# A change to a kernel

A Trainium2 kernel in raw Bass. Each change is traced through the code before it is run; then its result is given, and at the end why.

## The inputs

From the reference program:

~~~python
kernel_name = 'mk_hybrid_d1_jaxref_r4_9f74d3'
~~~

The reference program's inputs, by name, type and shape:

~~~text
L0_attn_a_x: float32 [4, 1024, 256]
L0_attn_a_Wq: float32 [256, 256]
L0_attn_a_bq: float32 [256]
L0_attn_a_Wk: float32 [256, 256]
L0_attn_a_bk: float32 [256]
L0_attn_a_Wv: float32 [256, 256]
L0_attn_a_bv: float32 [256]
L0_attn_a_Wo: float32 [256, 256]
L0_attn_a_bo: float32 [256]
L0_attn_b_Wqkv: float32 [256, 768]
L0_attn_b_bqkv: float32 [768]
L0_attn_b_Wout: float32 [256, 256]
L0_attn_b_bout: float32 [256]
L0_ffn_router_w: float32 [16, 256]
L0_ffn_router_b: float32 [16]
L0_ffn_w1: float32 [16, 256, 1024]
L0_ffn_b1: float32 [16, 1024]
L0_ffn_w2: float32 [16, 1024, 256]
L0_ffn_b2: float32 [16, 256]
~~~

## The kernel

This version passes the check below. Parts that the changes do not touch are left out, as marked.

~~~python
from contextlib import ExitStack
import concourse.bass as bass
import numpy as np
from concourse import mybir
F32 = mybir.dt.float32
BF16 = mybir.dt.bfloat16
F32R = mybir.dt.float32r
I32 = mybir.dt.int32
ALU = mybir.AluOpType
ACT = mybir.ActivationFunctionType
AX_X = mybir.AxisListType.X
AX_XY = mybir.AxisListType.XY
P = 128
LN_EPS = 1e-5
DEN_EPS = 1e-6
C_IDENT = 0
C_CAUSAL = 128
C_HEAD8 = 256
C_BLOCK = 264
C_KEEP = 536
C_STRICT = 568
C_IOTA = 696
C_EYE7 = 712
C_TRASH = 904
C_WIDTH = 968
def constants(batch_tiles, tiles):
    c = np.zeros((P, C_WIDTH), np.float32)
    p = np.arange(P)[:, None]
# ... lines 29 to 40 left out
def at_least(eng, sem, count):
    if isinstance(count, int) and count <= 0:
        return
    eng.wait_ge(sem, count)
def pipeline(eng, tiles, depth, turn_tiles, step, loop=True):
    def peeled(its):
        for it in its:
            step(it, it % turn_tiles, it // turn_tiles, lambda lag, it=it: 0 <= it - lag < tiles)
    if not loop:
        peeled(range(tiles + depth))
        return
    peeled(range(turn_tiles))
    with eng.Fori(1, tiles // turn_tiles) as turn:
        for u in range(turn_tiles):
            step(turn_tiles * turn + u, u, turn, lambda lag: True)
    peeled(range(tiles, tiles + depth))
class Buffers:
    def __init__(self, nc, stack):
        self.nc, self.stack = nc, stack
    def sb(self, name, shape, dt=F32):
        return self.stack.enter_context(self.nc.sbuf_tensor(name, shape, dt))
    def ps(self, name, shape=(P, 512), dt=F32):
        return self.stack.enter_context(self.nc.psum_tensor(name, list(shape), dt))
    def sem(self, name):
        return self.stack.enter_context(self.nc.semaphore(name))
class Shared:
    def __init__(self, buffers):
        self.buffers, self.made = buffers, {}
    def sem(self, name):
        if name not in self.made:
            self.made[name] = self.buffers.sem(name)
        return self.made[name]
def linear_attention(nc, core, x_in, wqkT, wvT, woT, bqk, bv, bo, rwT, rb):
    x, xn_all, cst, NT = core.x, core.xn, core.cst, core.NT
    NH, DH = 16, 16
    KD = 2
    LX, LA, LB, LC, LD, LE = 0, 1, 2, 3, 4, 5
    GT, NG = core.GT, NT // core.GT
    DONE = (GT - 1 + LE) % GT
    with ExitStack() as stack:
        B = Buffers(nc, stack)
# ... lines 82 to 84 left out
        routing = Routing(core, B, "a_", 0)
# ... lines 86 to 111 left out
        xr = B.sb("a_xr", [P, 2, 256])
# ... lines 113 to 115 left out
        loaded = B.sem("a_loaded")
# ... lines 117 to 147 left out
        xr_kept = B.sem("a_xr_kept")
# ... lines 149 to 153 left out
        N_LOADS = 9
        with nc.Block() as block:
            @block.sync
            def _(sp):
                def tokens(b):
                    sp.dma_start(x[:, 8 * b:8 * b + 8, :],
                                 x_in[1024 * b:1024 * b + 1024, :].rearrange("(t p) d -> p t d", p=P)).then_inc(x_here, 16)
                tokens(0)
                sp.dma_start(cst[:, :], core.cst_dram).then_inc(loaded, 16)
                for dst, src in ((wqk, wqkT), (wv, wvT), (wo, woT), (rw, rwT)):
                    sp.dma_start(dst[:, :, :], src.rearrange("(k p) n -> p k n", p=P)).then_inc(loaded, 16)
                sp.dma_start(bias_qk[:, :], bqk.rearrange("(g p) -> p g", p=P), allow_slow_non_contiguous=True).then_inc(loaded, 16)
                for dst, src, width in ((bias_v, bv, 256), (bias_o, bo, 256), (bias_r, rb, 16)):
                    sp.dma_start(dst[:, :], src[None, :].to_broadcast([P, width])).then_inc(loaded, 16)
                sp.wait_ge(x_here, 16)
                for b in range(1, 4):
                    tokens(b)
                sp.wait_ge(zero_made, 1)
                slots = core.NE * core.CAP
                sp.dma_start(core.slots_dram[0:slots, :].rearrange("(p a b) d -> p a (b d)", p=P, b=10),
                             zero[:, :].unsqueeze(1).to_broadcast([P, slots // P // 10, 2560])).then_inc(core.zeroed, 16)
            @block.gpsimd
            def _(pool):
                pool.memset(zero[:, :], 0.0).then_inc(zero_made, 1)
                pool.memset(core.minus_half[:, :], -0.5).then_inc(made, 1)
                pool.memset(state[:, :, :], 0.0).then_inc(made, 1)
                pool.memset(vaug[:, :, :, :], 1.0).then_inc(made, 1)
                pool.wait_ge(made, 3)
                pool.wait_ge(loaded, 16 * N_LOADS)
                FROM = GT + DONE + 3
                def step(it, u, turn, live):
                    par = u % 2
                    if live(LX):
                        i = it
                        at_least(pool, ln_chain, 3 * i + 3)
                        pool.tensor_tensor(rstd[:, par:par + 1], mv[:, par, 1:2], core.minus_half[:, :], ALU.pow).then_inc(ln_rstd, 1)
                    if live(LA):
                        i = it - LA
                        q = (par + LA) % 2
                        at_least(pool, phi_ready, i + 1)
                        at_least(pool, s_psum, 4 * (i - 1))
                        for half in range(2):
                            ins = pool.tensor_tensor(
                                qbd[:, q, half, :, :],
                                phi[:, q, half:half + 1, :].to_broadcast([P, 8, P]),
                                cst[:, C_HEAD8:C_HEAD8 + 8].unsqueeze(2).to_broadcast([P, 8, P]), ALU.mult)
                        ins.then_inc(qbd_ready, 1)
                    if live(LC):
                        i = it - LC
                        q = (par + LC) % 2
                        at_least(pool, x_chain, 5 * i + 5)
                        pool.tensor_tensor(rstd2[:, q:q + 1], mv2[:, q, 1:2], core.minus_half[:, :], ALU.pow).then_inc(r_rstd, 1)
                    if live(LC):
                        i = it - LC
                        q = (par + LC) % 2
                        at_least(pool, xr_ready, i + 1)
                        pool.tensor_copy(xn_all[:, i, :], xr[:, q, :]).then_inc(xr_kept, 1)
                    k = it - FROM
                    if k >= 0:
                        if k == 0:
                            pool.wait_ge(core.zeroed, 16)
                        pool.wait_ge(xr_kept, k + 1)
                        routing.scatter(pool, k)
                pipeline(pool, NT, LE, GT, step, loop=False)
                for i in range(NT + LE - FROM, NT):
                    pool.wait_ge(xr_kept, i + 1)
                    routing.scatter(pool, i)
                routing.wait_scattered(pool)
            @block.scalar
            def _(act):
                act.wait_ge(loaded, 16 * N_LOADS)
                def step(it, u, turn, live):
                    par = u % 2
                    if live(LA):
                        i, q = it - LA, (par + LA) % 2
                        at_least(act, xlnT_psum, i + 1)
                        at_least(act, v_psum, i - 1)
                        act.activation(xlnT[:, q, :, :], b_t[:, 0:256].rearrange("p (k t) -> p k t", k=KD), ACT.Copy).then_inc(xlnT_ready, 1)
                    if live(LC):
                        i = it - LC
                        at_least(act, oT_psum, i + 1)
                        at_least(act, y_psum, i)
                        act.activation(oT[:, :, :], b_c[:, 0:256].rearrange("p (k t) -> p k t", k=KD), ACT.Copy).then_inc(oT_ready, 1)
                    if live(LA):
                        i, q = it - LA, (par + LA) % 2
                        at_least(act, qk_psum, i + 1)
                        at_least(act, phi_ready, i - 1)
                        for g in range(4):
                            act.activation(er[:, q, 0, g, :], b_qk[:, P * g:P * g + P], ACT.Exp, bias=bias_qk[:, g:g + 1])
                        for g in range(4):
                            ins = act.activation(er[:, q, 1, g, :], b_qk[:, P * g:P * g + P], ACT.Relu, bias=bias_qk[:, g:g + 1])
                        ins.then_inc(er_ready, 1)
                    if live(LD):
                        i = it - LD
                        at_least(act, xrT_psum, i + 1)
                        at_least(act, logits_psum, i)
                        act.activation(xrT[:, :, :], b_t[:, 256:512].rearrange("p (k t) -> p k t", k=KD), ACT.Copy).then_inc(xrT_ready, 1)
                    if live(LB):
                        i = it - LB
                        at_least(act, k_psum, i + 1)
                        at_least(act, st_psum, i)
                        act.activation(ktok[:, :], b_v[:, 256:512], ACT.Copy).then_inc(ktok_ready, 1)
                    if u == DONE + 2 and live(LE + GT + 1):
                        routing.exponentials(act, turn - 1)
                pipeline(act, NT, LE, GT, step)
                routing.exponentials(act, NG - 1)
            @block.tensor
            def _(pe):
                pe.wait_ge(loaded, 16 * N_LOADS)
                pe.wait_ge(made, 3)
                def scores(it, par, live, g):
                    if live(LB):
                        i, q, half = it - LB, (par + LB) % 2, g // 2
                        if g == 0:
                            at_least(pe, phi_ready, i + 1)
                            at_least(pe, qbd_ready, i + 1)
                        at_least(pe, s_ready, 4 * i + g - 1)
                        pe.matmul(b_s[g % 2][:, :], phi[:, q, 2 + half, :],
                                  qbd[:, q, half, 4 * (g % 2):4 * (g % 2) + 4, :],
                                  start=True, stop=True).then_inc(s_psum, 1)
# ... lines 274 to 373 left out
            def _(dve):
                dve.wait_ge(loaded, 16 * N_LOADS)
                dve.wait_ge(made, 3)
                routing.prepare(dve)
                def variance(src, st, m, chain, done):
                    dve.memset(tick[:, 0:1], 0.0)
                    dve.bn_stats(st, src).then_inc(chain, 1)
                    at_least(dve, chain, done + 1)
                    dve.memset(tick[:, 1:2], 0.0)
                    dve.bn_aggr(m, st).then_inc(chain, 1)
                    at_least(dve, chain, done + 2)
                    dve.tensor_scalar(m[:, 1:2], m[:, 1:2], LN_EPS, None, ALU.add).then_inc(chain, 1)
                def mask(it, live, g):
                    if live(LB):
                        i = it - LB
                        at_least(dve, s_psum, 4 * i + g + 1)
                        at_least(dve, o_psum, i)
                        dve.tensor_tensor(sc[:, 4 * g:4 * g + 4, :],
                                          b_s[g % 2][:, :].rearrange("p (h t) -> p h t", h=4),
                                          cst[:, C_CAUSAL:C_CAUSAL + P].unsqueeze(1).to_broadcast([P, 4, P]),
                                          ALU.mult).then_inc(s_ready, 1)
                counts = b_st[:, 288:512]
                def route(k, u, turn, live):
                    if u == DONE and k >= 4 and live(LE + GT - 1):
                        routing.vector(dve, turn - 1, routing.CHOOSE[k - 4])
                    if u == DONE + 1 and k < 4 and live(LE + GT):
                        routing.vector(dve, turn - 1, routing.CHOOSE[8 + k])
                    if u == DONE + 2 and k >= 4 and live(LE + GT + 1):
                        routing.vector(dve, turn - 1, routing.PLACE[k - 4])
                    if u == DONE + 3 and k < 10 and live(LE + GT + 2):
                        routing.vector(dve, turn - 1, routing.PLACE[8 + k])
                def step(it, u, turn, live):
# ... lines 406 to 458 left out
                    if live(LB):
                        i, q = it - LB, (par + LB) % 2
                        at_least(dve, o_psum, i + 1)
                        ops = b_o[:, 0:272].rearrange("p (h e) -> p h e", h=NH)
                        dve.tensor_scalar(den[:, :], ops[:, :, DH], DEN_EPS, None, ALU.max).then_inc(o_chain, 1)
                        at_least(dve, o_chain, 2 * i + 1)
                        dve.reciprocal(rec[:, :], den[:, :]).then_inc(o_chain, 1)
# ... lines 466 to 492 left out
class Routing:
    CHOOSE = range(1, 13)
    TAKE_COUNTS = range(13, 15)
    PLACE = range(15, 33)
    STEPS = 32
    def __init__(self, core, buffers, name, call):
        B, NT, NE, GT = buffers, core.NT, core.NE, core.GT
        self.core, self.first = core, NT // GT * call
# ... lines 501 to 510 left out
        self.which = B.sb(name + "r_which", [P, 2, GT])
# ... lines 512 to 515 left out
        self.gap = B.sb(name + "r_gap", [P, 2, GT])
        self.total = B.sb(name + "r_total", [P, GT])
        self.scatter_at = B.sb(name + "r_scatter_at", [P, 2, NT], I32)
        sem = core.shared.sem
        self.chain = sem("r_chain")
        self.chosen = sem("r_chosen")
        self.exp_ready = sem("r_exp_ready")
        self.counts_psum = sem("r_counts_psum")
        self.slots_ready = sem("r_slots_ready")
        self.scattered = sem("r_scattered")
    def prepare(self, dve):
        dve.tensor_copy(self.strict[:, :], self.core.cst[:, C_STRICT:C_STRICT + P])
        dve.memset(self.ones[:, :], 1.0)
        dve.memset(self.hot_pad[:, :], 0.0)
        dve.memset(self.base[:, :], 0.0)
    def vector(self, dve, g, n, at=None):
        core = self.core
        NE, GT, NT, CAP = core.NE, core.GT, core.NT, core.CAP
        SLOTS = NE * CAP
        wide = [P, GT, NE]
        tiles = bass.ds(g * GT, GT)
        iota = core.cst[:, C_IOTA:C_IOTA + NE].unsqueeze(1).to_broadcast(wide)
        trash = core.cst[:, C_TRASH:C_TRASH + 2 * NT].rearrange("p (r t) -> p r t", r=2)[:, :, tiles]
        key, eq, rest, hot, which, top = self.key, self.eq, self.rest, self.hot, self.which, self.top
        pos, kept, gate, gap, total, where = self.pos, self.kept, self.gate, self.gap, self.total, self.where
        if n > 1:
            dve.wait_ge(self.chain, self.STEPS * (g + self.first) + n - 1)
        if n <= 11:
            r, part = (0, n) if n <= 6 else (1, n - 6)
# ... lines 545 to 559 left out
        elif n == 13:
            dve.wait_ge(self.counts_psum, g + self.first + 1)
            ins = dve.tensor_tensor(key[:, :, :], at[:, 0:NE * GT].rearrange("p (t e) -> p t e", e=NE),
                                    self.base[:, :].unsqueeze(1).to_broadcast(wide), ALU.add)
# ... lines 564 to 579 left out
        elif n == 24:
            dve.tensor_scalar(self.scatter_at[:, :, tiles], where[:, :, :], float(SLOTS), None, ALU.add).then_inc(self.slots_ready, 1)
            ins = dve.scalar_tensor_tensor(core.gather_at[:, :, tiles], pos[:, :, :], float(SLOTS), kept[:, :, :], ALU.add, ALU.mult)
        elif n == 25:
            dve.wait_ge(self.exp_ready, g + self.first + 1)
            ins = dve.tensor_scalar(total[:, :], gap[:, 1, :], 1.0, None, ALU.add)
        elif n == 26:
# ... lines 587 to 600 left out
        if n == 12:
            dve.wait_ge(self.chain, self.STEPS * (g + self.first) + n)
            dve.tensor_tensor(gap[:, 0, :], top[:, 1, :], top[:, 0, :], ALU.subtract).then_inc(self.chosen, 1)
    def exponentials(self, act, g):
        act.wait_ge(self.chosen, g + self.first + 1)
        act.activation(self.gap[:, 1, :], self.gap[:, 0, :], ACT.Exp).then_inc(self.exp_ready, 1)
    def count(self, pe, g, at):
        NE, GT = self.core.NE, self.core.GT
        width = NE * (GT + 1)
        pe.wait_ge(self.chosen, g + self.first + 1)
        pe.matmul(at[:, 0:width], self.strict[:, :], self.hot_pad[:, NE * GT:NE * GT + width], start=True, stop=False)
        for back in range(1, GT + 1):
            ins = pe.matmul(at[:, 0:width], self.ones[:, :], self.hot_pad[:, NE * (GT - back):NE * (GT - back) + width],
                            start=False, stop=(back == GT))
        ins.then_inc(self.counts_psum, 1)
    def wait_counts_taken(self, pe, g):
        pe.wait_ge(self.chain, self.STEPS * (g + self.first) + 14)
    def scatter(self, pool, i):
        core = self.core
        pool.wait_ge(self.slots_ready, i // core.GT + self.first + 1)
        for r in range(2):
            pool.indirect_dma_start(
                out=core.slots_dram[:, :], out_offset=bass.IndirectOffsetOnAxis(ap=self.scatter_at[:, r, i:i + 1], axis=0),
                in_=core.xn[:, i, :], in_offset=None).then_inc(self.scattered, 16)
    def wait_scattered(self, pool):
        core = self.core
        pool.wait_ge(self.scattered, 16 * 2 * core.GT * (self.first + core.NT // core.GT))
def experts(nc, core, w1, b1, w2, b2, name, call):
    NE, CAP = core.NE, core.CAP
    D, F = w1.shape[1], w1.shape[2]
    KD, KF, TS = D // P, F // P, CAP // P
    HALF = CAP // 2
    LT, LM = 0, 1
    BEFORE = NE * call
    with ExitStack() as stack:
        B = Buffers(nc, stack)
        w1b = B.sb(name + "e_w1", [P, KD, F])
        w1_high = B.sb(name + "e_w1_high", [P, KD, F], F32R)
        w1_low = B.sb(name + "e_w1_low", [P, KD, F], F32R)
        w2b = B.sb(name + "e_w2", [P, KF, D])
        w2_high = B.sb(name + "e_w2_high", [P, KF, D], F32R)
        w2_low = B.sb(name + "e_w2_low", [P, KF, D], F32R)
        b1b = B.sb(name + "e_b1", [P, 2, KF])
        b2b = B.sb(name + "e_b2", [P, 2, D])
        tok = B.sb(name + "e_tok", [P, 2, TS, D])
        tokT_high = B.sb(name + "e_tokT_high", [P, 2, KD, CAP], F32R)
        tokT_low = B.sb(name + "e_tokT_low", [P, 2, KD, CAP], F32R)
        RING = 4
        h = B.sb(name + "e_h", [P, RING, CAP])
        hT_high = B.sb(name + "e_hT_high", [P, KF, CAP], F32R)
        hT_low = B.sb(name + "e_hT_low", [P, KF, CAP], F32R)
        y = B.sb(name + "e_y", [P, 2, TS, D])
        psum, bank = core.psum, core.bank
        w1_loaded = core.shared.sem("e_w1_loaded")
        w2_loaded = core.shared.sem("e_w2_loaded")
        b2_loaded = [core.shared.sem(f"e_b2_loaded{u}") for u in range(2)]
        tok_loaded = [core.shared.sem(f"e_tok_loaded{u}") for u in range(2)]
        w1_halved = core.shared.sem("e_w1_halved")
        w1_split = core.shared.sem("e_w1_split")
        w2_halved = core.shared.sem("e_w2_halved")
        w2_split = core.shared.sem("e_w2_split")
# ... lines 662 to 672 left out
        T_AFTER = [1, 3, 5]
        T_GROUPS = [(6, [(0, 0, 4)]), (7, [(1, 0, 4)]), (6, [(0, 4, TS - 4), (1, 4, TS - 4)])]
        def turns(eng, depth, step):
            first = 4
            for it in range(first):
                step(it, it % 2, it // 2, lambda lag, it=it: 0 <= it - lag < NE)
            with eng.Fori(first // 2, NE // 2) as turn:
                for u in range(2):
                    step(2 * turn + u, u, turn, lambda lag: True)
            for it in range(NE, NE + depth):
                step(it, it % 2, it // 2, lambda lag, it=it: 0 <= it - lag < NE)
        with nc.Block() as block:
            @block.sync
            def _(sp):
                def step(it, u, turn, live):
                    if live(0):
                        e, g = it, it + BEFORE
                        at_least(sp, tokT_psum, 3 * (g - 1))
                        sp.dma_start(tok[:, u, :, :], core.slots_dram[bass.ds(e * CAP, CAP), :].rearrange("(p t) d -> p t d", t=TS)).then_inc(tok_loaded[u], 16)
                        at_least(sp, w1_split, g)
                        sp.dma_start(w1b[:, :, :], w1[bass.ds(e, 1), :, :].rearrange("o (k p) f -> p (o k) f", p=P)).then_inc(w1_loaded, 16)
                        sp.dma_start(b1b[:, u, :], b1[bass.ds(e, 1), :, :].rearrange("o p c -> (o p) c")).then_inc(w1_loaded, 16)
                        at_least(sp, y_ready, TS * (g - 1))
                        sp.dma_start(b2b[:, u, :], b2[bass.ds(e, 1), :].to_broadcast([P, D])).then_inc(b2_loaded[u], 16)
                        at_least(sp, w2_split, g)
                        sp.dma_start(w2b[:, :, :], w2[bass.ds(e, 1), :, :].rearrange("o (c p) d -> p (o c) d", p=P)).then_inc(w2_loaded, 16)
                    if live(2):
                        e, g = it - 2, it - 2 + BEFORE
                        at_least(sp, y_ready, TS * (g + 1))
                        sp.dma_start(core.expert_out[bass.ds(e * CAP, CAP), :].rearrange("(p t) d -> p t d", t=TS), y[:, u, :, :]).then_inc(y_stored[u], 16)
                turns(sp, 2, step)
                for u in range(2):
                    sp.wait_ge(y_stored[u], 16 * (NE // 2) * (call + 1))
            @block.gpsimd
            def _(pool):
                def step(it, u, turn, live):
                    e, g = it, it + BEFORE
                    pool.wait_ge(w1_halved, g + 1)
                    pool.tensor_tensor(w1_low[:, :, :], w1b[:, :, :], w1_high[:, :, :].bitcast(F32), ALU.subtract).then_inc(w1_split, 1)
                    pool.wait_ge(w2_halved, g + 1)
                    pool.tensor_tensor(w2_low[:, :, :], w2b[:, :, :], w2_high[:, :, :].bitcast(F32), ALU.subtract).then_inc(w2_split, 1)
                turns(pool, 0, step)
            @block.tensor
            def _(pe):
                def transposes(g, u, turn, n):
                    b, runs = T_GROUPS[n]
                    if n == 0:
                        pe.wait_ge(tok_loaded[u], 16 * ((turn + BEFORE // 2) + 1))
                    at_least(pe, tokT_ready, 3 * g + n - 1 if n != 1 else 3 * g - 1)
                    at = 0
                    for k, t0, m in runs:
                        for t in range(t0, t0 + m):
                            ins = pe.transpose(bank[b][:, at:at + P], tok[:, u, t, P * k:P * k + P], ident)
                            at += P
                    ins.then_inc(tokT_psum, 1)
                def step(it, u, turn, live):
                    if not live(LM):
                        for n in range(3):
                            transposes(it + BEFORE, u, turn, n)
                        return
                    e, g, v = it - LM, it - LM + BEFORE, 1 - u
                    pe.wait_ge(w1_split, g + 1)
                    pe.wait_ge(tokT_ready, 3 * (g + 1))
                    for c in range(KF):
                        at_least(pe, h_made, KF * g + c - 1)
                        f = slice(P * c, P * c + P)
                        for half in range(2):
                            s = slice(HALF * half, HALF * half + HALF)
                            for k in range(KD):
                                out = bank[2 * (c % 2) + half][:, 0:HALF]
                                high, low = w1_high[:, k, f], w1_low[:, k, f]
                                pe.matmul(out, high, tokT_high[:, v, k, s], start=(k == 0), stop=False)
                                pe.matmul(out, high, tokT_low[:, v, k, s], start=False, stop=False)
                                ins = pe.matmul(out, low, tokT_high[:, v, k, s], start=False, stop=(k == KD - 1))
                        ins.then_inc(h_psum, 1)
                        if live(LT) and c in T_AFTER:
                            transposes(it + BEFORE, u, turn, T_AFTER.index(c))
                    pe.wait_ge(w2_split, g + 1)
                    def product(t, chunks):
                        s = slice(P * t, P * t + P)
                        for c in chunks:
                            if t == 0 or c == KF - 1:
                                pe.wait_ge(h_split, KF * g + c + 1)
                            out = bank[4 + t % 2][:, 0:D]
                            high, low = hT_high[:, c, s], hT_low[:, c, s]
                            pe.matmul(out, high, w2_high[:, c, :], start=(c == 0), stop=False)
                            pe.matmul(out, high, w2_low[:, c, :], start=False, stop=False)
                            ins = pe.matmul(out, low, w2_high[:, c, :], start=False, stop=(c == KF - 1))
                        return ins
                    at_least(pe, y_ready, TS * g)
                    for t in range(2):
                        product(t, range(KF - 1))
                    for t in range(2):
                        product(t, [KF - 1]).then_inc(y_psum, 1)
                    for t in range(2, TS):
                        at_least(pe, y_ready, TS * g + t - 1)
                        product(t, range(KF)).then_inc(y_psum, 1)
                turns(pe, 1, step)
            @block.scalar
            def _(act):
                def step(it, u, turn, live):
                    if live(LM):
                        e, g, v = it - LM, it - LM + BEFORE, 1 - u
                        act.wait_ge(w2_loaded, 16 * (g + 1))
                        at_least(act, y_psum, TS * g)
                        act.activation(w2_high[:, :, :], w2b[:, :, :], ACT.Copy).then_inc(w2_halved, 1)
                        for c in range(KF + 1):
                            if c < KF:
                                act.wait_ge(h_psum, KF * g + c + 1)
                                at_least(act, h_split, KF * g + c - RING + 1)
                                act.activation(h[:, c % RING, :].rearrange("p (a b) -> p a b", a=2), psum[:, 2 * (c % 2):2 * (c % 2) + 2, 0:HALF],
                                               ACT.Gelu, bias=b1b[:, v, c:c + 1]).then_inc(h_made, 1)
                            if c >= 1:
                                act.wait_ge(h_made, KF * g + c)
                                act.activation(hT_high[:, c - 1, :], h[:, (c - 1) % RING, :], ACT.Copy).then_inc(h_high, 1)
                    if live(0):
                        e, g = it, it + BEFORE
                        act.wait_ge(w1_loaded, 32 * (g + 1))
                        at_least(act, h_psum, KF * g)
                        act.activation(w1_high[:, :, :], w1b[:, :, :], ACT.Copy).then_inc(w1_halved, 1)
                turns(act, 1, step)
            @block.vector
            def _(dve):
                def transposed(g, u, n):
                    b, runs = T_GROUPS[n]
                    dve.wait_ge(tokT_psum, 3 * g + n + 1)
                    k0, t0, m = runs[0]
                    if len(runs) == 1:
                        at, src = (slice(None), u, k0, slice(P * t0, P * (t0 + m))), bank[b][:, 0:P * m]
                    else:
                        at = (slice(None), u, slice(None), slice(P * t0, P * (t0 + m)))
                        src = bank[b][:, 0:KD * P * m].rearrange("p (k s) -> p k s", k=KD)
                    dve.tensor_copy(tokT_high[at], src).then_inc(tokT_chain, 1)
                    dve.wait_ge(tokT_chain, 3 * g + n + 1)
                    dve.tensor_tensor(tokT_low[at], src, tokT_high[at].bitcast(F32), ALU.subtract).then_inc(tokT_ready, 1)
                def step(it, u, turn, live):
                    if not live(LM):
                        for n in range(3):
                            transposed(it + BEFORE, u, n)
                    else:
                        e, g = it - LM, it - LM + BEFORE
                        for c in range(KF):
                            dve.wait_ge(h_high, KF * g + c + 1)
                            dve.tensor_tensor(hT_low[:, c, :], h[:, c % RING, :], hT_high[:, c, :].bitcast(F32), ALU.subtract).then_inc(h_split, 1)
                            if live(LT) and c in T_AFTER:
                                transposed(it + BEFORE, u, T_AFTER.index(c))
                    if live(LM):
                        e, g, v = it - LM, it - LM + BEFORE, 1 - u
                        before = turn - 1 if u == 0 else turn
                        at_least(dve, y_stored[v], 16 * (before + BEFORE // 2))
                        dve.wait_ge(b2_loaded[v], 16 * (before + 1 + BEFORE // 2))
                        for t in range(TS):
                            dve.wait_ge(y_psum, TS * g + t + 1)
                            dve.tensor_tensor(y[:, v, t, :], bank[4 + t % 2][:, 0:D], b2b[:, v, :], ALU.add).then_inc(y_ready, 1)
                turns(dve, 1, step)
class Gathered:
    RING = 4
    def __init__(self, core, buffers, name, call):
        self.core, self.turns, self.tiles = core, core.NT // self.RING * call, core.NT * call
        self.rows = buffers.sb(name + "g_rows", [P, self.RING, 2, 256])
        self.fetched = [core.shared.sem(f"g_fetched{u}") for u in range(self.RING)]
        self.added = core.shared.sem("g_added")
    def gather(self, pool, i):
        core, R = self.core, self.RING
        if i >= R:
            pool.wait_ge(self.added, 2 * (i - R + 1 + self.tiles))
        for r in range(2):
            pool.indirect_dma_start(
                out=self.rows[:, i % R, r, :], out_offset=None, in_=core.expert_out[:, :],
                in_offset=bass.IndirectOffsetOnAxis(ap=core.gather_at[:, r, i:i + 1], axis=0)).then_inc(self.fetched[i % R], 16)
    def add(self, dve, turn, u, i):
        x = self.core.x
        dve.wait_ge(self.fetched[u], 32 * (turn + 1 + self.turns))
        for r in range(2):
            dve.scalar_tensor_tensor(x[:, i, :], self.rows[:, u, r, :], self.core.weight[:, r, bass.ds(i, 1)], x[:, i, :],
                                     ALU.mult, ALU.add).then_inc(self.added, 1)
            dve.wait_ge(self.added, 2 * (i + self.tiles) + r + 1)
def combine(nc, core, out):
    NT, x, R = core.NT, core.x, Gathered.RING
    with ExitStack() as stack:
        B = Buffers(nc, stack)
        rows_in = Gathered(core, B, "c_", 1)
        stored = B.sem("c_stored")
        with nc.Block() as block:
            @block.gpsimd
            def _(pool):
                for i in range(NT):
                    rows_in.gather(pool, i)
            @block.vector
            def _(dve):
                with dve.Fori(0, NT // R) as turn:
                    for u in range(R):
                        rows_in.add(dve, turn, u, R * turn + u)
            @block.sync
            def _(sp):
                with sp.Fori(0, NT // R) as turn:
                    sp.wait_ge(rows_in.added, 2 * (R * (turn + 1) + rows_in.tiles))
                    sp.dma_start(out[bass.ds(turn * R * P, R * P), :].rearrange("(t p) d -> p t d", p=P),
                                 x[:, bass.ds(turn * R, R), :]).then_inc(stored, 16)
                sp.wait_ge(stored, 16 * (NT // R))
def nystrom_attention(nc, core, wqkT, wvT, woT, bqk, bv, bo, rwT, rb):
    x, xn_all, cst, NT = core.x, core.xn, core.cst, core.NT
    KD, BT = 2, 8
    NB = NT // BT
    PR = 8
    ITERS = 6
    SIM1, SIM2, SIM3 = 1.0 / 64, 1.0 / 1024, 1.0 / 64
    with ExitStack() as stack:
        B = Buffers(nc, stack)
# ... lines 882 to 929 left out
        xr = B.sb("n_xr", [P, 2, 256])
        xrT = B.sb("n_xrT", [P, KD, P])
        psum, bank = core.psum, core.bank
        routing = Routing(core, B, "n_", 1)
# ... lines 934 to 940 left out
        S = {name: B.sem("n_" + name) for name in names}
        ident = cst[:, C_IDENT:C_IDENT + P]
        eye = [cst[:, C_EYE7 + 64 * n:C_EYE7 + 64 * n + 64].unsqueeze(1).to_broadcast([P, 4, 64]) for n in range(3)]
        TOP, LOW = slice(0, 64), slice(64, P)
        X_PER, Y_PER = 1 + 3 * ITERS - 1, 1 + ITERS
        def x_count(b, n, what):
            return X_PER * b + (1 if n < 0 else 1 + 3 * n + what + 1)
        def y_count(b, n):
            return Y_PER * b + n + 2
        def first(b):
            return isinstance(b, int) and b == 0
        SLOTS = 2 * (BT - 1) + 7
        def stages(slot, project, b):
            for lag, stage in ((2, "normalise"), (3, "transpose"), (5, "v"), (4, "qk"), (0, "add"), (1, "stats"), (6, "sums")):
                t, odd = divmod(slot - lag, 2)
                if not odd and 0 <= t < BT:
                    project(b, t, stage)
        def batches(eng, project, pairs, inverse, rows, loop=True):
            def tail(b, step):
                if not first(b + 1):
                    rows(b, BT + step)
            def body(b, more):
                pairs(b, "open")
                tail(b - 1, 0)
                if eng is nc.tensor:
                    pairs(b, "landmarks")
                    pairs(b, 0)
                    tail(b - 1, 1)
                else:
                    tail(b - 1, 1)
                    pairs(b, 0)
                    pairs(b, "landmarks")
                pairs(b, 1)
                tail(b - 1, 2)
                for step in range(2, PR):
                    pairs(b, step)
                if more:
                    stages(0, project, b + 1)
                pairs(b, PR)
                if more:
                    stages(1, project, b + 1)
                pairs(b, "close")
                if more:
                    stages(2, project, b + 1)
                pairs(b, PR + 1)
                for slot in range(3 * ITERS + 1):
                    for group in range(2):
                        inverse(b, (slot + 2) // 3 - 1, (slot + 2) % 3, group)
                    if more:
                        stages(slot + 3, project, b + 1)
                for step in range(BT):
                    rows(b, step)
            for slot in range(SLOTS):
                stages(slot, project, 0)
            body(0, True)
            if loop:
                with eng.Fori(1, NB - 1) as b:
                    body(b, True)
            else:
                for b in range(1, NB - 1):
                    body(b, True)
            body(NB - 1, False)
            for step in range(3):
                tail(NB - 1, step)
        with nc.Block() as block:
            @block.sync
            def _(sp):
                for dst, src in ((wqk, wqkT), (wv, wvT), (wo, woT), (rw, rwT)):
                    sp.dma_start(dst[:, :, :], src.rearrange("(k p) n -> p k n", p=P)).then_inc(S["loaded"], 16)
                sp.dma_start(bias_qk[:, :], bqk.rearrange("(g p) -> p g", p=P), allow_slow_non_contiguous=True).then_inc(S["loaded"], 16)
                sp.dma_start(bias_v[:, :], bv[None, :].to_broadcast([P, 256])).then_inc(S["loaded"], 16)
                sp.dma_start(bias_o[:, :], bo[None, :].to_broadcast([P, 256])).then_inc(S["loaded"], 16)
                sp.dma_start(bias_r[:, :], rb[None, :].to_broadcast([P, 16])).then_inc(S["loaded"], 16)
            @block.gpsimd
            def _(pool):
                AHEAD = 2
                pool.memset(p_blk[:, :, :], 0.0).then_inc(S["made"], 1)
                pool.memset(q3_blk[:, :, :], 0.0).then_inc(S["made"], 1)
                pool.memset(z_blk[:, :, :], 0.0).then_inc(S["made"], 1)
                pool.wait_ge(S["made"], 3)
                pool.memset(z_blk[TOP, :, 16:17], 1.0).then_inc(S["made"], 1)
                pool.memset(z_blk[LOW, :, 33:34], 1.0).then_inc(S["made"], 1)
                def project(b, t, stage):
                    if stage == "stats":
                        pool.wait_ge(S["ln_chain"], 3 * (BT * b + t) + 3)
                        pool.tensor_tensor(rstd[:, :], mv[:, 1:2], core.minus_half[:, :], ALU.pow).then_inc(S["rstd_ready"], 1)
                        if BT * b + t + AHEAD < NT:
                            rows_in.gather(pool, BT * b + t + AHEAD)
                def pairs(b, step):
                    if step == 2:
                        pool.wait_ge(S["sums_ready"], 2 * BT * b + 2 * BT)
                        at_least(pool, S["s1_psum"], 2 * BT * b)
                        for k in range(KD):
                            ins = pool.tensor_tensor(k_blk[:, k, :, :], k_sum[:, k:k + 1, :].to_broadcast([P, 8, 64]),
                                                     cst[:, C_HEAD8:C_HEAD8 + 8].unsqueeze(2).to_broadcast([P, 8, 64]), ALU.mult)
                        ins.then_inc(S["k_blk_ready"], 1)
                        pool.tensor_copy(qT[:, :, :], q_next[:, :, :]).then_inc(S["q_moved"], 1)
                def inverse(b, n, what, group):
                    tile, odd = divmod(3 * (n + 1) + what - 3, 2)
                    if group == 1 and not odd and 0 <= tile < BT and b > 0:
                        send(BT * (b - 1) + tile)
                def rows(b, step):
                    if 0 <= step - 2 < BT:
                        i = BT * b + step - 2
                        pool.wait_ge(S["x_chain"], 5 * i + 5)
                        pool.tensor_tensor(rstd2[:, :], mv2[:, 1:2], core.minus_half[:, :], ALU.pow).then_inc(S["r_rstd"], 1)
                        pool.wait_ge(S["xr_ready"], i + 1)
                        pool.tensor_copy(xn_all[:, i, :], xr[:, step % 2, :]).then_inc(S["xr_kept"], 1)
                def send(i):
                    pool.wait_ge(S["xr_kept"], i + 1)
                    routing.scatter(pool, i)
                for i in range(AHEAD):
                    rows_in.gather(pool, i)
                batches(pool, project, pairs, inverse, rows, loop=False)
                for i in range(NT - BT, NT):
                    send(i)
                routing.wait_scattered(pool)
            @block.scalar
            def _(act):
                act.wait_ge(S["loaded"], 16 * 8)
                act.wait_ge(S["made"], 5)
                def project(b, t, stage):
                    i = BT * b + t
                    if stage == "transpose":
                        act.wait_ge(S["xlnT_psum"], i + 1)
                        at_least(act, S["v_psum"], i - 1)
# ... lines 1067 to 1118 left out
                    def exponentials(half):
                        if step < BT:
                            act.wait_ge(S["s1_shifted"], 2 * (BT * b + step) + half + 1)
                            at_least(act, S["e1T_psum"], 2 * (BT * b + max(step - 1, 0)))
                            act.activation(e1[:, step % 2, 8 * half:8 * half + 8, :], s1[:, half, :, :], ACT.Exp, scale=SIM1).then_inc(S["e1_ready"], 1)
# ... lines 1124 to 1143 left out
            def _(pe):
                pe.wait_ge(S["loaded"], 16 * 8)
                pe.wait_ge(S["made"], 5)
                def project(b, t, stage):
# ... lines 1148 to 1298 left out
                def row_logits(i):
                    pe.wait_ge(S["xrT_ready"], i + 1)
                    for k in range(KD):
                        ins = pe.matmul(bank[6][:, 256:272], xrT[:, k, :], rw[:, k, :], start=(k == 0), stop=(k == KD - 1))
                    ins.then_inc(S["logits_psum"], 1)
# ... lines 1304 to 1306 left out
            def _(dve):
                dve.wait_ge(S["loaded"], 16 * 8)
                dve.wait_ge(S["made"], 5)
                routing.prepare(dve)
                def variance(src, st, m, chain, done):
                    dve.memset(tick[:, 0:1], 0.0)
                    dve.bn_stats(st, src).then_inc(chain, 1)
                    at_least(dve, chain, done + 1)
                    dve.memset(tick[:, 1:2], 0.0)
                    dve.bn_aggr(m, st).then_inc(chain, 1)
                    at_least(dve, chain, done + 2)
                    dve.tensor_scalar(m[:, 1:2], m[:, 1:2], LN_EPS, None, ALU.add).then_inc(chain, 1)
                def project(b, t, stage):
                    i, u = BT * b + t, t % 2
# ... lines 1321 to 1342 left out
                ROUTE = {2: range(1, 5), 3: range(5, 9), 4: range(9, 13), 6: range(13, 19), 7: range(19, 25),
                         8: range(25, 29), PR + 1: range(29, 33)}
                def pairs(b, step):
# ... lines 1346 to 1380 left out
                    if step < PR:
# ... lines 1382 to 1385 left out
                        at_least(dve, S["e3_ready"], PR * b)
                        dve.tensor_scalar(neg3[:, step:step + 1], max3[:, step:step + 1], -SIM3, None, ALU.mult).then_inc(S["neg3_ready"], 1)
                    if 1 <= step <= PR:
                        n, u = PR * b + step - 1, (step - 1) % 2
# ... lines 1390 to 1418 left out
                def rows(b, step):
# ... lines 1420 to 1451 left out
                    if 0 <= step - 2 < BT:
# ... lines 1453 to 1455 left out
                        at_least(dve, S["xr_kept"], BT * b + max(step - 3, 0))
                        dve.tensor_scalar(xr[:, u, :], x[:, i, :], mv2[:, 0:1], rstd2[:, :], ALU.subtract, ALU.mult).then_inc(S["xr_ready"], 1)
                    if 0 <= step - 3 < BT:
                        i = BT * b + step - 3
# ... lines 1460 to 1467 left out
def build_program(nc, a, out):
    with ExitStack() as stack:
        B = Buffers(nc, stack)
        core = Core()
        core.NT, core.NE, core.CAP, core.GT = 32, 16, 640, 8
        slots, spare = core.NE * core.CAP, 2 * core.NT * P
        core.x = B.sb("x_tokens", [P, core.NT, 256])
        core.cst = B.sb("const", [P, C_WIDTH])
        core.cst_dram = a["const"]
        core.minus_half = B.sb("minus_half", [P, 1])
        core.gather_at = B.sb("gather_at", [P, 2, core.NT], I32)
        core.weight = B.sb("gate_weight", [P, 2, core.NT])
        core.psum = B.ps("psum", [P, 8, 512])
        core.bank = [core.psum[:, i, :] for i in range(8)]
        core.slots_dram = nc.dram_tensor("slots_dram", [slots + spare, 256], F32, kind="Internal").ap()
        core.expert_out = nc.dram_tensor("expert_out", [slots, 256], F32, kind="Internal").ap()
        core.zeroed = B.sem("zeroed")
        core.shared = Shared(B)
        with ExitStack() as tokens:
            core.xn = Buffers(nc, tokens).sb("xn_tokens_a", [P, core.NT, 256])
            linear_attention(nc, core, a["x"], a["a_wqkT"], a["a_wvT"], a["a_woT"], a["a_bqk"], a["a_bv"], a["a_bo"],
                             a["rwT"], a["rb"])
        experts(nc, core, a["w1"], a["b1"], a["w2"], a["b2"], "f_", 0)
        with ExitStack() as tokens:
            core.xn = Buffers(nc, tokens).sb("xn_tokens_b", [P, core.NT, 256])
            nystrom_attention(nc, core, a["n_wqk"], a["n_wv"], a["n_wo"], a["n_bqk"], a["n_bv"], a["n_bo"],
                              a["rwT"], a["rb"])
        experts(nc, core, a["w1"], a["b1"], a["w2"], a["b2"], "g_", 1)
        combine(nc, core, out)
def kernel(**inputs):
    import concourse.bacc as _bacc
    from concourse.bass_utils import run_bass_kernel_spmd as _run
    z = {k.removeprefix("L0_"): np.asarray(v) for k, v in inputs.items()}
    wqkv, bqkv = z["attn_b_Wqkv"], z["attn_b_bqkv"]
# ... lines 1502 to 1525 left out
    aps = {k: nc.dram_tensor("in_" + k, v.shape, mybir.dt.from_np(v.dtype), kind="ExternalInput").ap() for k, v in arrays.items()}
    out = nc.dram_tensor("out", [4096, 256], F32, kind="ExternalOutput").ap()
# ... lines 1528 to 1531 left out
~~~

## The check

Each version is built for the chip and then run in the instruction-level simulator with its race detector on. The run must end, and the outputs must be finite and agree with the reference within bounds. A version can fail by a data race, a semaphore race, a deadlock, NaN or inf, wrong values, a read of memory that it has not written, or a refusal by the build. The simulator fills memory that was never written with NaN and refuses most reads of bytes that still belong to an earlier tile. The race detector takes semaphore waits and drains, with what follows from them, as order. Queue order serves between TensorE's matmuls and transposes, except in the row-tile case below; on another engine it does not order a compute instruction's write after an earlier compute instruction's read, whatever the distance. It also counts as data races, when nothing orders them, two engines on one PSUM bank and 32-partition quadrant, reads included; two matmuls from different row tiles of one tiling mode into one bank and quadrant; and two Pool instructions in which different Q7 cores both read or both write the same 16 partitions, the cores being counted from each operand's start partition. A wait on an engine's compute instruction covers its earlier compute instructions. Most reads of SBUF or PSUM bytes last written under another tensor's name are refused, padding included.

## Change 1, to the kernel above

~~~diff
--- before.py
+++ after.py
@@ -168,6 +168,8 @@
                 sp.wait_ge(x_here, 16)
                 for b in range(1, 4):
                     tokens(b)
+                load_w1(sp, core, *core.first_layer, 0, 0)
+                load_w2(sp, core, core.second_layer, 0)
                 sp.wait_ge(zero_made, 1)
                 slots = core.NE * core.CAP
                 sp.dma_start(core.slots_dram[0:slots, :].rearrange("(p a b) d -> p a (b d)", p=P, b=10),
@@ -218,7 +220,8 @@
                 for i in range(NT + LE - FROM, NT):
                     pool.wait_ge(xr_kept, i + 1)
                     routing.scatter(pool, i)
-                routing.wait_scattered(pool)
+                for g in (NG - 2, NG - 1):
+                    routing.wait_scattered(pool, g)
             @block.scalar
             def _(act):
                 act.wait_ge(loaded, 16 * N_LOADS)
@@ -522,7 +525,7 @@
         self.exp_ready = sem("r_exp_ready")
         self.counts_psum = sem("r_counts_psum")
         self.slots_ready = sem("r_slots_ready")
-        self.scattered = sem("r_scattered")
+        self.scattered = [sem(f"r_scattered{odd}") for odd in range(2)]
     def prepare(self, dve):
         dve.tensor_copy(self.strict[:, :], self.core.cst[:, C_STRICT:C_STRICT + P])
         dve.memset(self.ones[:, :], 1.0)
@@ -621,10 +624,16 @@
         for r in range(2):
             pool.indirect_dma_start(
                 out=core.slots_dram[:, :], out_offset=bass.IndirectOffsetOnAxis(ap=self.scatter_at[:, r, i:i + 1], axis=0),
-                in_=core.xn[:, i, :], in_offset=None).then_inc(self.scattered, 16)
-    def wait_scattered(self, pool):
-        core = self.core
-        pool.wait_ge(self.scattered, 16 * 2 * core.GT * (self.first + core.NT // core.GT))
+                in_=core.xn[:, i % core.xn.shape[1], :], in_offset=None).then_inc(self.scattered[i // core.GT % 2], 16)
+    def wait_scattered(self, pool, g):
+        pool.wait_ge(self.scattered[g % 2], 16 * 2 * self.core.GT * (self.first // 2 + g // 2 + 1))
+def load_w1(sp, core, w1, b1, e, u):
+    loaded = core.shared.sem("e_w1_loaded")
+    sp.dma_start(core.w1b[:, :, :], w1[bass.ds(e, 1), :, :].rearrange("o (k p) f -> p (o k) f", p=P)).then_inc(loaded, 16)
+    sp.dma_start(core.b1b[:, u, :], b1[bass.ds(e, 1), :, :].rearrange("o p c -> (o p) c")).then_inc(loaded, 16)
+def load_w2(sp, core, w2, e):
+    loaded = core.shared.sem("e_w2_loaded")
+    sp.dma_start(core.w2b[:, :, :], w2[bass.ds(e, 1), :, :].rearrange("o (c p) d -> p (o c) d", p=P)).then_inc(loaded, 16)
 def experts(nc, core, w1, b1, w2, b2, name, call):
     NE, CAP = core.NE, core.CAP
     D, F = w1.shape[1], w1.shape[2]
@@ -634,13 +643,11 @@
     BEFORE = NE * call
     with ExitStack() as stack:
         B = Buffers(nc, stack)
-        w1b = B.sb(name + "e_w1", [P, KD, F])
+        w1b, w2b, b1b = core.w1b, core.w2b, core.b1b
         w1_high = B.sb(name + "e_w1_high", [P, KD, F], F32R)
         w1_low = B.sb(name + "e_w1_low", [P, KD, F], F32R)
-        w2b = B.sb(name + "e_w2", [P, KF, D])
         w2_high = B.sb(name + "e_w2_high", [P, KF, D], F32R)
         w2_low = B.sb(name + "e_w2_low", [P, KF, D], F32R)
-        b1b = B.sb(name + "e_b1", [P, 2, KF])
         b2b = B.sb(name + "e_b2", [P, 2, D])
         tok = B.sb(name + "e_tok", [P, 2, TS, D])
         tokT_high = B.sb(name + "e_tokT_high", [P, 2, KD, CAP], F32R)
@@ -689,13 +696,14 @@
                         e, g = it, it + BEFORE
                         at_least(sp, tokT_psum, 3 * (g - 1))
                         sp.dma_start(tok[:, u, :, :], core.slots_dram[bass.ds(e * CAP, CAP), :].rearrange("(p t) d -> p t d", t=TS)).then_inc(tok_loaded[u], 16)
-                        at_least(sp, w1_split, g)
-                        sp.dma_start(w1b[:, :, :], w1[bass.ds(e, 1), :, :].rearrange("o (k p) f -> p (o k) f", p=P)).then_inc(w1_loaded, 16)
-                        sp.dma_start(b1b[:, u, :], b1[bass.ds(e, 1), :, :].rearrange("o p c -> (o p) c")).then_inc(w1_loaded, 16)
+                        if not (isinstance(it, int) and it == 0):
+                            at_least(sp, w1_split, g)
+                            load_w1(sp, core, w1, b1, e, u)
                         at_least(sp, y_ready, TS * (g - 1))
                         sp.dma_start(b2b[:, u, :], b2[bass.ds(e, 1), :].to_broadcast([P, D])).then_inc(b2_loaded[u], 16)
-                        at_least(sp, w2_split, g)
-                        sp.dma_start(w2b[:, :, :], w2[bass.ds(e, 1), :, :].rearrange("o (c p) d -> p (o c) d", p=P)).then_inc(w2_loaded, 16)
+                        if not (isinstance(it, int) and it == 0):
+                            at_least(sp, w2_split, g)
+                            load_w2(sp, core, w2, e)
                     if live(2):
                         e, g = it - 2, it - 2 + BEFORE
                         at_least(sp, y_ready, TS * (g + 1))
@@ -1011,6 +1019,8 @@
                 sp.dma_start(bias_v[:, :], bv[None, :].to_broadcast([P, 256])).then_inc(S["loaded"], 16)
                 sp.dma_start(bias_o[:, :], bo[None, :].to_broadcast([P, 256])).then_inc(S["loaded"], 16)
                 sp.dma_start(bias_r[:, :], rb[None, :].to_broadcast([P, 16])).then_inc(S["loaded"], 16)
+                load_w1(sp, core, *core.first_layer, 0, 0)
+                load_w2(sp, core, core.second_layer, 0)
             @block.gpsimd
             def _(pool):
                 AHEAD = 2
@@ -1045,7 +1055,9 @@
                         pool.wait_ge(S["x_chain"], 5 * i + 5)
                         pool.tensor_tensor(rstd2[:, :], mv2[:, 1:2], core.minus_half[:, :], ALU.pow).then_inc(S["r_rstd"], 1)
                         pool.wait_ge(S["xr_ready"], i + 1)
-                        pool.tensor_copy(xn_all[:, i, :], xr[:, step % 2, :]).then_inc(S["xr_kept"], 1)
+                        if step == 2 and b >= 2:
+                            routing.wait_scattered(pool, b - 2)
+                        pool.tensor_copy(xn_all[:, i % (2 * BT), :], xr[:, step % 2, :]).then_inc(S["xr_kept"], 1)
                 def send(i):
                     pool.wait_ge(S["xr_kept"], i + 1)
                     routing.scatter(pool, i)
@@ -1054,7 +1066,8 @@
                 batches(pool, project, pairs, inverse, rows, loop=False)
                 for i in range(NT - BT, NT):
                     send(i)
-                routing.wait_scattered(pool)
+                for g in (NB - 2, NB - 1):
+                    routing.wait_scattered(pool, g)
             @block.scalar
             def _(act):
                 act.wait_ge(S["loaded"], 16 * 8)
@@ -1482,6 +1495,11 @@
         core.slots_dram = nc.dram_tensor("slots_dram", [slots + spare, 256], F32, kind="Internal").ap()
         core.expert_out = nc.dram_tensor("expert_out", [slots, 256], F32, kind="Internal").ap()
         core.zeroed = B.sem("zeroed")
+        core.first_layer, core.second_layer = (a["w1"], a["b1"]), a["w2"]
+        _, D, F = a["w1"].shape
+        core.w1b = B.sb("expert_w1", [P, D // P, F])
+        core.w2b = B.sb("expert_w2", [P, F // P, D])
+        core.b1b = B.sb("expert_b1", [P, 2, F // P])
         core.shared = Shared(B)
         with ExitStack() as tokens:
             core.xn = Buffers(nc, tokens).sb("xn_tokens_a", [P, core.NT, 256])
@@ -1489,7 +1507,7 @@
                              a["rwT"], a["rb"])
         experts(nc, core, a["w1"], a["b1"], a["w2"], a["b2"], "f_", 0)
         with ExitStack() as tokens:
-            core.xn = Buffers(nc, tokens).sb("xn_tokens_b", [P, core.NT, 256])
+            core.xn = Buffers(nc, tokens).sb("xn_tokens_b", [P, 2 * core.GT, 256])
             nystrom_attention(nc, core, a["n_wqk"], a["n_wv"], a["n_wo"], a["n_bqk"], a["n_bv"], a["n_bo"],
                               a["rwT"], a["rb"])
         experts(nc, core, a["w1"], a["b1"], a["w2"], a["b2"], "g_", 1)
~~~

### Trace

1. The hunks, in order.
 - Linear `sync`: adds `load_w1` and `load_w2` after the token loads (`w1b`, `b1b[:, 0]`, `w2b`, semaphores `e_w1_loaded`, `e_w2_loaded`).
 - Linear `gpsimd`: the final wait becomes two, for groups NG-2 and NG-1.
 - `Routing`: `scattered` becomes a list of two semaphores.
 - `scatter`: source index `i % core.xn.shape[1]`, increments `scattered[i // GT % 2]`; `wait_scattered` takes g; the helpers `load_w1` and `load_w2` are added.
 - `experts`: `w1b`, `w2b`, `b1b` come from `core`; loads are skipped at integer `it == 0`.
 - Nystrom `sync`: adds the preload for call 1.
 - Nystrom `rows` on Pool: a wait at step 2 for b >= 2, and the copy goes to `i % (2 * BT)`; the final waits are split.
 - `build_program`: three buffers for the whole program; `xn_tokens_b` shrinks to 16 tiles.

2. Who fills the weights of expert 0 in call 0? `load_w1` adds 16 for `w1b` and 16 for `b1b[:, 0]`; `load_w2` adds 16. In `experts`, ScalarE at it=0 waits `w1_loaded >= 32 * (g + 1)` = 32, and at it=1 waits `w2_loaded >= 16`. `Shared` returns the same semaphore for the same name, made in the program-wide `B`, so it outlives the linear stack. Pool reads `w1b` after `w1_halved >= 1`, which ScalarE raises after its own wait. The first reads are ordered after full DMA counts.

3. Do the counts stay aligned afterwards? it=1, g=1: SP waits `w1_split >= 1`, loads, and the total becomes 64 = 32*(1+1). A middle trip, it=8: `w1_split >= 8`, total 288 = 32*9. it=15: total 512. The Fori starts at turn 2, so `isinstance(it, int)` is false there and the load is made each time. The peeled trips past NE are not `live(0)`. After call 0, `w1_loaded` is 512 and `w2_loaded` is 256.

4. Call 1: the Nystrom preload brings these to 544 and 272; ScalarE at g=16 waits 32*17 = 544, then 16*17 = 272. The next load, g=17, waits `w1_split >= 17`, which follows Pool's reading after ScalarE passed 544. No later increment can fill the count for an earlier wait. The parity of `b1b` is u=0 for it=0, and `v = 1 - u` = 0 at it=1, matching.

5. The preload of call 1 no longer waits `w1_split >= 16` or `w2_split >= 16`. Can it overwrite `w1b` or `w2b` while expert 15 is read? It is issued in a new `nc.Block`, after the block of `experts` call 0 is left. In that block Pool's last instruction is the `w2_low` subtraction of g=15, and ScalarE's last reading of `b1b` is a Gelu. The same Nystrom `sync` body begins with DMAs into `wqk` and others that take space released by the experts' stack, with no wait in front; these are equally dependent on the join between blocks. The SP body of call 0 also ends on `y_stored` at 16*8 for both slots, and y of g=15 needs the `y_psum` products, which need `w2_split >= 16`, `h_split`, and so all of ScalarE's Gelus and both Pool splits. So even the semaphore chain on SP itself places every reader of the three buffers before the preload.

6. Does anything else touch the buffers while the call 0 preload is in flight across the block end? `expert_w1`, `expert_w2`, `expert_b1` have their own allocations in `build_program`, held to the end; linear attention's printed lines name none of them. The names written and read are the same. The first later write to `w1b` is behind `w1_split >= 1`, which needs the preload's count.

7. Scatter counts. Each group has 8 tiles, two DMAs a tile, 16 each: 256. Call 0: groups 0 and 2 on semaphore 0, groups 1 and 3 on semaphore 1, 512 each. Final waits: g=2 gives 256*(0+1+1) = 512, g=3 gives the same. All call 0 scatters are covered, as the old 1024 total did.

8. Call 1: `first` is 4. Batch 2 waits g=0: 256*(2+0+1) = 768 on semaphore 0. Has Pool issued the whole of group 0? In `inverse`, `3 * (n + 1) + what - 3` is slot-1, so slots 1, 3, ..., 15 of the 19 give tiles 0 to 7; group b-1 is sent during batch b's inverse. Group 0 went out in batch 1, before `rows(2, 2)`. No cycle: Pool waits only for DMAs already issued, each after its own `xr_kept` and `slots_ready`.

9. Could increments of another group meet that wait? At batch 2 group 1 is in flight, but on semaphore 1. Group 2, on semaphore 0, is sent only in batch 3's inverse, after the wait. Batch 3 waits g=1: 768 on semaphore 1, while group 2 is on semaphore 0. The finals are 1024 and 1024. The Trainium skill's DMA page warns that DMAs sharing a semaphore can fill an intermediate count; here each threshold equals everything issued on that semaphore.

10. Ring of `xn`: batch 0 uses 0-7, batch 1 uses 8-15, batch 2 uses 0-7 again. Tile 16, at `rows(2, 2)`, writes slot 0 after the wait for group 0. Tiles 22 and 23 are written in the tail of body 3, slots 6 and 7, covered by the same wait earlier on Pool. Tile 24 writes slot 8 after the g=1 wait. Scatter of tile 16 reads 16 % 16 = 0 before batch 4 could exist. The last sends, 24 to 31, read 8-15, in bounds. In call 0 `shape[1]` is 32, so the index is i. Whether an unprinted line also reads `xn_all` by tile cannot be seen; the printed readers are the scatters only.

11. Is every slot written before its scatter? `send` waits `xr_kept >= i + 1`, still one increment per tile. The copy stays SBUF to SBUF on Pool, legal.

12. Space. Experts hold the same three buffers as before. Nystrom loses 16 KiB of `xn` and gains `w1b` + `w2b` + `b1b`: with KF = 8 that is 8192 + 8192 + 64 bytes, about level. The Nystrom total is not printed, so no sum can be formed for it. Linear attention grows by those 16.1 KiB; its visible large buffers (`x`, `xn` at 32 KiB each, `zero` 10 KiB, `qbd` 16 KiB) leave wide room. `b1b` at 64 bytes is the only residual in Nystrom.

13. Weighing. The riskiest new accesses are the ring overwrite at `rows(2, 2)`, closed by `routing.wait_scattered(pool, b - 2)` with exact thresholds, and the call 1 preload, closed by SP's final `y_stored` waits. What stays open is the Nystrom space and unprinted uses of `xn_all`. The forecast is a pass.

Verdict before the run: it passes the check (chance of passing: 87 in 100).

### Result

The version passed the check.

## Why change 1 passed

A near version failed with a semaphore race:

~~~text
SemaphoreRace: Pool (I-7130) waits for semaphore $106 r_scattered >= 1440, which can be met by Pool (I-6965) (incremented it to 1424), Pool (I-6968) (incremented it to 1440) and also by Pool (I-7102) (incremented it to 1776), Pool (I-7105) (incremented it to 1792): on hardware the wait may pass after either.
~~~

From that version to this one:

~~~diff
--- before.py
+++ after.py
@@ -221,5 +221,6 @@
                     pool.wait_ge(xr_kept, i + 1)
                     routing.scatter(pool, i)
-                routing.wait_scattered(pool, NT)
+                for g in (NG - 2, NG - 1):
+                    routing.wait_scattered(pool, g)
             @block.scalar
             def _(act):
@@ -525,5 +526,5 @@
         self.counts_psum = sem("r_counts_psum")
         self.slots_ready = sem("r_slots_ready")
-        self.scattered = sem("r_scattered")
+        self.scattered = [sem(f"r_scattered{odd}") for odd in range(2)]
     def prepare(self, dve):
         dve.tensor_copy(self.strict[:, :], self.core.cst[:, C_STRICT:C_STRICT + P])
@@ -624,7 +625,7 @@
             pool.indirect_dma_start(
                 out=core.slots_dram[:, :], out_offset=bass.IndirectOffsetOnAxis(ap=self.scatter_at[:, r, i:i + 1], axis=0),
-                in_=core.xn[:, i % core.xn.shape[1], :], in_offset=None).then_inc(self.scattered, 16)
-    def wait_scattered(self, pool, tiles):
-        pool.wait_ge(self.scattered, 16 * 2 * (self.core.GT * self.first + tiles))
+                in_=core.xn[:, i % core.xn.shape[1], :], in_offset=None).then_inc(self.scattered[i // core.GT % 2], 16)
+    def wait_scattered(self, pool, g):
+        pool.wait_ge(self.scattered[g % 2], 16 * 2 * self.core.GT * (self.first // 2 + g // 2 + 1))
 def load_w1(sp, core, w1, b1, e, u):
     loaded = core.shared.sem("e_w1_loaded")
@@ -1055,6 +1056,6 @@
                         pool.tensor_tensor(rstd2[:, :], mv2[:, 1:2], core.minus_half[:, :], ALU.pow).then_inc(S["r_rstd"], 1)
                         pool.wait_ge(S["xr_ready"], i + 1)
-                        if i >= 2 * BT:
-                            routing.wait_scattered(pool, i - 2 * BT + 1)
+                        if step == 2 and b >= 2:
+                            routing.wait_scattered(pool, b - 2)
                         pool.tensor_copy(xn_all[:, i % (2 * BT), :], xr[:, step % 2, :]).then_inc(S["xr_kept"], 1)
                 def send(i):
@@ -1066,5 +1067,6 @@
                 for i in range(NT - BT, NT):
                     send(i)
-                routing.wait_scattered(pool, NT)
+                for g in (NB - 2, NB - 1):
+                    routing.wait_scattered(pool, g)
             @block.scalar
             def _(act):
~~~

The easiest place to break was the reuse of `xn_all` slots, now `i % (2 * BT)`. The copy of tile 16 overwrites slot 0, so tile 0's scatters must have read it.

The near version kept one semaphore and waited per tile for `16 * 2 * (self.core.GT * self.first + tiles)`. With `first` 4, the message's 1440 is 32 * (32 + 13), so `i` is 28. By then the inverse of batch 3 had issued tiles 16 to 23, which takes the semaphore to 32 * (32 + 24) = 1792, the last value in the message. Increments of later scatters could therefore meet a wait meant for tile 12.

The rule is in the message: different increments must not be able to meet one wait. The Trainium skill's DMA page gives the hardware ground: DMAs in flight on one semaphore can fill an intermediate count.

This version keeps two semaphores, `self.scattered[i // core.GT % 2]`, and waits once per group. Batch 2 waits for 256 * (2 + 0 + 1) = 768 on semaphore 0, where nothing more has been issued, since group 1 counts on the other one. Batch 3 waits for 768 on semaphore 1 while group 2 counts on semaphore 0. Every threshold is the full issued total.

The weight preload of call 1 follows SP's final `y_stored` waits.

The trace in hindsight. The forecast was right. Steps 8 to 10 decided it: group 0 is issued in batch 1, each threshold of 768 equals everything issued on its semaphore, and the wait precedes the overwrite. Step 9 names the hazard that the near version met.



Step 12 rests on unprinted space totals. Step 10 rests on left-out lines for other readers of `xn_all`. The pass settles for the simulator that the build found space and that no unseen use of the shortened ring failed the check. The chip itself was not run.

To carry over. When a ring reuses buffers that several in-flight DMAs read, check that each increment a wait does not count is ordered after that wait or after the increments it counts; where the engine that waits also issues all those DMAs, as Pool does here, a threshold equal to everything issued so far on that semaphore ensures this, and splitting groups over alternating semaphores gives such a threshold if the next group on the same semaphore is issued after the wait.
